# A change to a kernel

A Trainium2 kernel in Tile for eight cores. Each change is traced through the code before it is run; then its result is given, and at the end why.

## The inputs

From the reference program:

~~~python
kernel_name = 'mk_recurrent_d1_jaxref_r4_b42087'
~~~

The reference program's inputs, by name, type and shape, before any split over the cores:

~~~text
L0_attn_hidden_states: bfloat16 [4, 512, 1024]
L0_attn_Wq: bfloat16 [1024, 1024]
L0_attn_Wk: bfloat16 [1024, 1024]
L0_attn_Wv: bfloat16 [1024, 1024]
L0_attn_Wo: bfloat16 [1024, 1024]
L0_ffn_weight: bfloat16 [1024, 1024]
L0_ffn_bias: bfloat16 [1024]
L0_ffn_gate_w: bfloat16 [8, 1024]
L0_ffn_in_channel_scale: bfloat16 [8, 1024]
L0_ffn_out_channel_scale: bfloat16 [8, 1024]
~~~

## The kernel

This version passes the check below.

~~~python
from contextlib import ExitStack
import numpy as np
import ml_dtypes
import concourse.bass as bass
import concourse.tile as tile
from concourse import mybir
from concourse.libnrt import (
    PhysicalAddress,
    get_dma_mask_from_physical,
    logical_to_physical_core_id,
)
BF = mybir.dt.bfloat16
F32 = mybir.dt.float32
ACT = mybir.ActivationFunctionType
ALU = mybir.AluOpType
AX = mybir.AxisListType
POOL = mybir.EngineType.Pool
SP = mybir.EngineType.SP
def input_shard_spec():
    batch = ("core_a", "core_b")
    return {
        "L0_attn_hidden_states": (batch, None, None),
        "L0_attn_Wq": (None, "hbm"),
        "L0_attn_Wk": (None, "hbm"),
        "L0_attn_Wv": (None, "hbm"),
        "L0_attn_Wo": (None, "hbm"),
        "L0_ffn_weight": ("hbm", None),
        "L0_ffn_bias": ("hbm",),
        "L0_ffn_out_channel_scale": (None, "hbm"),
    }
def _tables():
    inv = 1.0 / 10000.0 ** (np.arange(0, 64, 2, dtype=np.float32) / 64)
    ang = np.arange(512, dtype=np.float32)[None, :] * inv[:, None].astype(np.float32)
    cs = np.stack([np.cos(ang), np.sin(ang)], axis=1)
    return np.tile(cs, (4, 1, 1)).astype(ml_dtypes.bfloat16)
def kernel(tc: tile.TileContext, ins: dict, outs: list) -> None:
    nc = tc.nc
    out = outs[0]
    x = ins["L0_attn_hidden_states"]
    cs_dram = nc.inline_tensor(_tables(), name="rot_tables")
    id_dram = nc.inline_tensor(np.eye(128, dtype=ml_dtypes.bfloat16), name="ident128")
    with ExitStack() as st:
        cst = st.enter_context(tc.sbuf_pool(name="cst", bufs=1))
        wk = st.enter_context(tc.sbuf_pool(name="wk", bufs=2))
        pmm = st.enter_context(tc.psum_pool(name="pmm", bufs=2))
        ps_ = st.enter_context(tc.psum_pool(name="ps", bufs=4))
        pt_ = st.enter_context(tc.psum_pool(name="pt", bufs=2))
        peerT = [cst.tile([128, 4, 128], BF, name=f"peerT{q}") for q in range(4)]
        pieces = [(0, 0, 512), (1, 0, 512), (2, 0, 512), (3, 0, 256), (3, 256, 256)]
        gath = [cst.tile([128, 8, n], BF, name=f"gath{i}") for i, (_, _, n) in enumerate(pieces)]
        x_sb = [cst.tile([128, 1024], BF, name=f"x{t}") for t in range(4)]
        Wv = cst.tile([128, 8, 512], BF, name="Wv")
        Wq = cst.tile([128, 8, 512], BF, name="Wq")
        Wk = cst.tile([128, 8, 512], BF, name="Wk")
        Wo_own = cst.tile([128, 4, 512], BF, name="Wo_own")
        Wo_peer = cst.tile([128, 4, 512], BF, name="Wo_peer")
        wt = cst.tile([128, 4, 1024], BF, name="wt")
        gate = cst.tile([8, 1024], BF, name="gate")
        ics4 = cst.tile([128, 1024], BF, name="ics4")
        ocs4 = cst.tile([128, 512], BF, name="ocs4")
        bias_b = cst.tile([128, 512], BF, name="bias_b")
        cs = cst.tile([128, 2, 512], BF, name="cs")
        ident = cst.tile([128, 128], BF, name="ident")
        warm = cst.tile([128, 1], F32, name="warm")
        nc.vector.memset(warm[:], 0.0)
        mhalf = cst.tile([128, 1], F32, name="mhalf")
        nc.vector.memset(mhalf[:], -0.5)
        nc.scalar.activation(warm[:], warm[:], ACT.Exp)
        wz = cst.tile([128, 512], BF, name="wz")
        nc.vector.memset(wz[:], 0.0)
        wps = pmm.tile([128, 512], F32, name="mm")
        for i in range(11):
            nc.tensor.matmul(wps[:], lhsT=wz[:, 0:128], rhs=wz[:], start=True, stop=True)
        def wview(w):
            return w[:, :].rearrange("(k p) c -> p k c", p=128)
        for t in range(4):
            nc.sync.dma_start(x_sb[t][:], x[0, t * 128:(t + 1) * 128, :])
        nc.scalar.dma_start(ident[:], id_dram[:, :])
        nc.scalar.dma_start(gate[:], ins["L0_ffn_gate_w"][:, :])
        for hh in range(2):
            nc.sync.dma_start(Wv[:, hh * 4:hh * 4 + 4, :], wview(ins["L0_attn_Wv"])[:, hh * 4:hh * 4 + 4, :])
        nc.sync.dma_start(Wk[:], wview(ins["L0_attn_Wk"]))
        nc.sync.dma_start(cs[:], cs_dram[:, :, :])
        nc.sync.dma_start(Wq[:], wview(ins["L0_attn_Wq"]))
        for r in range(4):
            nc.sync.dma_start(ics4[32 * r:32 * r + 8, :], ins["L0_ffn_in_channel_scale"][:, :])
            nc.sync.dma_start(ocs4[32 * r:32 * r + 8, :], ins["L0_ffn_out_channel_scale"][:, :])
        nc.sync.dma_start(wt[:], ins["L0_ffn_weight"][:, :].rearrange("(i p) k -> p i k", p=128))
        nc.sync.dma_start(bias_b[:], ins["L0_ffn_bias"][:].rearrange("(a c) -> a c", a=1).broadcast_to([128, 512]))
        pid = nc.sync.partition_id()
        half = nc.sync.snap(pid % 2)
        wo = ins["L0_attn_Wo"]
        nc.sync.dma_start(Wo_own[:], wo[bass.ds(half * 512, 512), :].rearrange("(k p) c -> p k c", p=128))
        nc.sync.dma_start(Wo_peer[:], wo[bass.ds(512 - half * 512, 512), :].rearrange("(k p) c -> p k c", p=128))
        flags = cst.tile([128, 8, 1], F32, name="flags")
        shared = [t[:] for t in peerT] + [t[:] for t in gath] + [flags[:]]
        scope = ExitStack()
        cc = scope.enter_context(tc.collective(replica_groups=[list(range(8))], shared_outs=shared, sems=10))
        vaug = [cst.tile([128, 8, 65], BF, name=f"vaug{t}") for t in range(4)]
        for t in range(4):
            nc.gpsimd.memset(vaug[t][:, :, 64:65], 1.0)
        rtp = cst.tile([128, 4, 4, 32], BF, name="rtp")
        nc.gpsimd.memset(rtp[:], 0.0)
        st.enter_context(tc.manual_schedule(engines={mybir.EngineType.PE}))
        xnT = cst.tile([128, 8, 512], BF, name="xnT")
        xns = {}
        mvs = {}
        def stats(t):
            rs = cst.tile([128, 1], F32, name=f"rs{t}")
            mv = cst.tile([128, 2], F32, name=f"mv{t}")
            if t == 1:
                junk = wk.tile([128, 1024], BF, name="t2")
                nm = cst.tile([128, 1], F32, name="nm")
                nc.scalar.activation(junk[:], x_sb[t][:], ACT.Copy, accum_out=mv[:, 0:1])
                nc.scalar.mul(nm[:], mv[:, 0:1], -1.0 / 1024)
                nc.scalar.activation(junk[:], x_sb[t][:], ACT.Square, bias=nm[:], accum_out=mv[:, 1:2])
                nc.gpsimd.tensor_scalar(rs[:], mv[:, 1:2], 1.0 / 1024, 1e-5, op0=ALU.mult, op1=ALU.add)
                mean = (nm[:], ALU.add)
            else:
                stt = cst.tile([128, 2, 6], F32, name=f"stt{t}")
                nc.vector.bn_stats(stt[:, 0, :], x_sb[t][:, 0:512])
                yield
                nc.vector.bn_stats(stt[:, 1, :], x_sb[t][:, 512:1024])
                nc.vector.bn_aggr(mv[:], stt[:])
                nc.gpsimd.tensor_scalar(rs[:], mv[:, 1:2], 1e-5, None, op0=ALU.add)
                mean = (mv[:, 0:1], ALU.subtract)
            nc.gpsimd.tensor_tensor(rs[:], rs[:], mhalf[:], op=ALU.pow)
            mvs[t] = (mean, rs)
            yield
        def norm(t):
            (mean, op), rs = mvs[t]
            xn = wk.tile([128, 1024], BF, name="raw" if t < 2 else "t1")
            nc.vector.tensor_scalar(xn[:], x_sb[t][:], mean, rs[:], op0=op, op1=ALU.mult)
            xns[t] = xn
        def trans(t):
            pst = ps_.tile([128, 8, 128], BF, name="s")
            for k in range(8):
                nc.tensor.transpose(pst[:, k, :], xns[t][:, k * 128:(k + 1) * 128], ident[:])
            if t < 2:
                nc.scalar.copy(xnT[:, :, t * 128:(t + 1) * 128], pst[:])
            elif t == 2:
                nc.vector.tensor_copy(xnT[:, :, t * 128:(t + 1) * 128], pst[:])
            else:
                nc.vector.tensor_copy(xnT[:, 0:4, t * 128:(t + 1) * 128], pst[:, 0:4, :])
                nc.scalar.copy(xnT[:, 4:8, t * 128:(t + 1) * 128], pst[:, 4:8, :])
        gT = cst.tile([128, 8, 8], BF, name="gT")
        def gate_trans():
            pst = pt_.tile([128, 8, 8], BF, name="t")
            for k in range(8):
                nc.tensor.transpose(pst[:, k, :], gate[:, k * 128:(k + 1) * 128], ident[0:8, 0:8])
            nc.scalar.copy(gT[:], pst[:])
        vmm = {}
        def vproj(t, eng, ks=range(8)):
            if t not in vmm:
                vmm[t] = pmm.tile([128, 512], F32, name="mm")
            mm = vmm[t]
            for k in ks:
                nc.tensor.matmul(mm[:], lhsT=xnT[:, k, t * 128:(t + 1) * 128], rhs=Wv[:, k, :], start=(k == 0), stop=(k == 7))
            if ks[-1] == 7:
                src = mm[:].rearrange("p (h d) -> p h d", d=64)
                if eng == "act":
                    nc.scalar.copy(vaug[t][:, :, 0:64], src)
                else:
                    nc.vector.tensor_copy(vaug[t][:, :, 0:64], src)
        rT4 = cst.tile([128, 512], BF, name="rT4")
        def router_logits():
            lg = pt_.tile([128, 4, 8], F32, name="t")
            for t in range(4):
                for k in range(8):
                    nc.tensor.matmul(lg[:, t, :], lhsT=xnT[:, k, t * 128:(t + 1) * 128], rhs=gT[:, k, :], start=(k == 0), stop=(k == 7))
            mx = cst.tile([128, 4], F32, name="mx")
            nc.vector.tensor_reduce(mx[:], lg[:], axis=AX.X, op=ALU.max)
            ex = cst.tile([128, 4, 8], F32, name="ex")
            nc.vector.tensor_tensor(ex[:], lg[:], mx[:].unsqueeze(2).broadcast_to([128, 4, 8]), op=ALU.subtract)
            nc.scalar.activation(ex[:], ex[:], ACT.Exp)
            sm = cst.tile([128, 4], F32, name="sm")
            nc.vector.tensor_reduce(sm[:], ex[:], axis=AX.X, op=ALU.add)
            nc.vector.reciprocal(sm[:], sm[:])
            nc.vector.tensor_tensor(ex[:], ex[:], sm[:].unsqueeze(2).broadcast_to([128, 4, 8]), op=ALU.mult)
            nc.gpsimd.tensor_copy(rtp[:, :, :, 0:8], ex[:].unsqueeze(2).broadcast_to([128, 4, 4, 8]))
        def router_trans():
            prt = pt_.tile([128, 512], BF, name="t")
            for t in range(4):
                nc.tensor.transpose(prt[:, t * 128:(t + 1) * 128], rtp[:, t, :, :].rearrange("p r e -> p (r e)"), ident[:])
            nc.vector.tensor_copy(rT4[:], prt[:])
        rot = {}
        PT = {}
        raws = {}
        def proj(nm, W, g, e):
            if e == 0:
                raws[nm, g] = wk.tile([128, 2, 512], BF, name="raw")
            raw = raws[nm, g]
            mm = pmm.tile([128, 512], F32, name="mm")
            for k in range(8):
                nc.tensor.matmul(mm[:], lhsT=W[:, k, g * 256 + e:(g + 1) * 256:2], rhs=xnT[:, k, :], start=(k == 0), stop=(k == 7))
            nc.scalar.copy(raw[:, e, :], mm[:])
            if e == 1:
                t1 = wk.tile([128, 2, 512], BF, name="t1")
                t2 = wk.tile([128, 2, 512], BF, name="t2")
                nc.vector.tensor_tensor(t1[:], raw[:], cs[:, 0:1, :].broadcast_to([128, 2, 512]), op=ALU.mult)
                nc.vector.tensor_tensor(t2[:], raw[:], cs[:, 1:2, :].broadcast_to([128, 2, 512]), op=ALU.mult)
                r = cst.tile([128, 2, 512], BF, name=f"rot_{nm}{g}")
                for e_ in range(2):
                    nc.vector.tensor_tensor(r[:, e_, :], t1[:, e_, :], t2[:, 1 - e_, :], op=ALU.add)
                rot[nm, g] = r
        def scores(g, kt):
            N = 512 - kt * 128
            P = cst.tile([128, 4, N], BF, name=f"P{g}{kt}")
            PT[g, kt] = P
            sp = [ps_.tile([128, 512], F32, name="s") for _ in range(4)]
            for e in range(2):
                for h in range(4):
                    rows = slice(32 * h, 32 * h + 32)
                    nc.tensor.matmul(
                        sp[h][:, 0:N],
                        lhsT=rot["k", g][rows, e, kt * 128:(kt + 1) * 128],
                        rhs=rot["q", g][rows, e, kt * 128:512],
                        start=(e == 0), stop=(e == 1), tile_position=(32 * h, 0),
                    )
            for h in range(4):
                nc.scalar.activation(P[:, h, :], sp[h][:, 0:N], ACT.Exp, scale=0.125)
            nc.gpsimd.affine_select(
                P[:, :, 0:128], P[:, :, 0:128], pattern=[[0, 4], [1, 128]],
                compare_op=ALU.is_ge, fill=0.0, base=0, channel_multiplier=-1,
            )
        wbT = cst.tile([128, 8, 512], BF, name="wbT")
        def wsign(i):
            nc.scalar.activation(wt[:, i, :], wt[:, i, :], ACT.Sign)
        def wtrans(i):
            pst = pt_.tile([128, 8, 128], BF, name="t")
            for k in range(8):
                nc.tensor.transpose(pst[:, k, :], wt[:, i, k * 128:(k + 1) * 128], ident[:])
            nc.vector.tensor_copy(wbT[:, :, i * 128:(i + 1) * 128], pst[:])
        xs = cst.tile([128, 8, 512], BF, name="xs")
        def in_scale(q):
            pi = [ps_.tile([128, 512], F32, name="s") for _ in range(4)]
            for r in range(4):
                k = q * 4 + r
                rows = slice(32 * r, 32 * r + 8)
                nc.tensor.matmul(pi[r][:], lhsT=ics4[rows, k * 128:(k + 1) * 128], rhs=rT4[rows, :], start=True, stop=True, tile_position=(32 * r, 0))
            for r in range(4):
                k = q * 4 + r
                if r % 2:
                    nc.scalar.copy(xs[:, k, :], pi[r][:])
                    nc.gpsimd.tensor_tensor(xs[:, k, :], xs[:, k, :], xnT[:, k, :], op=ALU.mult)
                else:
                    nc.vector.tensor_tensor(xs[:, k, :], pi[r][:], xnT[:, k, :], op=ALU.mult)
        osc = cst.tile([128, 4, 512], BF, name="osc")
        def out_scale():
            po = [ps_.tile([128, 512], F32, name="s") for _ in range(4)]
            for t in range(4):
                rows = slice(32 * t, 32 * t + 8)
                nc.tensor.matmul(po[t][:], lhsT=rT4[rows, t * 128:(t + 1) * 128], rhs=ocs4[rows, :], start=True, stop=True, tile_position=(32 * t, 0))
            for t in range(4):
                nc.scalar.copy(osc[:, t, :], po[t][:])
        zz = {}
        fmm = {}
        def ffn(t, c0=0, n=512, ks=range(8)):
            if t not in zz:
                zz[t] = cst.tile([128, 512], F32, name=f"z{t}")
            if (t, c0) not in fmm:
                fmm[t, c0] = pmm.tile([128, 512], F32, name="mm")
            mm = fmm[t, c0]
            for k in ks:
                nc.tensor.matmul(mm[:, 0:n], lhsT=xs[:, k, t * 128:(t + 1) * 128], rhs=wbT[:, k, c0:c0 + n], start=(k == 0), stop=(k == 7))
            if ks[-1] != 7:
                return
            u = wk.tile([128, 512], BF, name="u")
            nc.vector.tensor_tensor(u[:, 0:n], mm[:, 0:n], osc[:, t, c0:c0 + n], op=ALU.mult)
            nc.vector.tensor_tensor(u[:, 0:n], u[:, 0:n], bias_b[:, c0:c0 + n], op=ALU.add)
            th = wk.tile([128, 512], F32, name="th")
            nc.scalar.activation(th[:, 0:n], u[:, 0:n], ACT.Tanh, scale=0.5)
            nc.vector.scalar_tensor_tensor(zz[t][:, c0:c0 + n], th[:, 0:n], 1.0, u[:, 0:n], op0=ALU.add, op1=ALU.mult)
        ats = {}
        aT = [cst.tile([128, 4, 128], BF, name=f"aT{t}") for t in range(4)]
        rc = cst.tile([128, 4, 8, 1], F32, name="rc")
        def av(t, g):
            if t not in ats:
                ats[t] = cst.tile([128, 8, 64], BF, name=f"at{t}")
            at = ats[t]
            pa = pt_.tile([128, 4, 65], F32, name="t")
            for h in range(4):
                for kt in range(t + 1):
                    o = (t - kt) * 128
                    nc.tensor.matmul(pa[:, h, :], lhsT=PT[g, kt][:, h, o:o + 128], rhs=vaug[kt][:, g * 4 + h, :], start=(kt == 0), stop=(kt == t))
            r = rc[:, t, g * 4:g * 4 + 4, :]
            nc.vector.reciprocal(r, pa[:, :, 64:65])
            nc.vector.tensor_tensor(at[:, g * 4:(g + 1) * 4, :], pa[:, :, 0:64], r.broadcast_to([128, 4, 64]), op=ALU.mult)
        def at_trans(t):
            pst = pt_.tile([128, 4, 128], BF, name="t")
            flat = ats[t][:].rearrange("p h d -> p (h d)")
            for i in range(4):
                nc.tensor.transpose(pst[:, i, :], flat[:, i * 128:(i + 1) * 128], ident[:])
            nc.scalar.copy(aT[t][:], pst[:])
        def swap(cc, t):
            for arm in tc.SwitchCoreId([POOL], n=256):
                n4 = arm.node_id_4
                me = arm.pa.phys
                ph = logical_to_physical_core_id(arm.logical ^ 1, n4)
                tgt = PhysicalAddress.from_phys(ph, node_id=n4)
                mask = get_dma_mask_from_physical(me, ph)
                assert mask == 0xFFFF
                cc.remote_dma(
                    peerT[t][:], aT[t][:], remote_sem=cc.sems[t],
                    pid=tgt.pnc, routing_id=tgt.rid, dma_engine_mask=mask,
                )
            cc.wait_inc(cc.sems[t], 16, acquire=[peerT[t][:]])
        off = nc.vector.snap(nc.vector.partition_id() % 2 * 512)
        def oproj(i):
            t, c0, n = pieces[i]
            mm = pmm.tile([128, 512], F32, name="mm")
            for k in range(4):
                nc.tensor.matmul(mm[:, 0:n], lhsT=aT[t][:, k, :], rhs=Wo_own[:, k, c0:c0 + n], start=(k == 0), stop=False)
            for k in range(4):
                nc.tensor.matmul(mm[:, 0:n], lhsT=peerT[t][:, k, :], rhs=Wo_peer[:, k, c0:c0 + n], start=False, stop=(k == 3))
            y = wk.tile([128, 512], BF, name="y")
            nc.vector.scalar_tensor_tensor(y[:, 0:n], mm[:, 0:n], 0.5, zz[t][:, c0:c0 + n], op0=ALU.mult, op1=ALU.mult)
            nc.vector.tensor_tensor(gath[i][:, 0, :], y[:, 0:n], x_sb[t][:, bass.ds(off + c0, n)], op=ALU.add)
        def send(cc, i):
            t, c0, n = pieces[i]
            for arm in tc.SwitchCoreId([POOL, SP], n=256):
                lg_ = arm.logical
                rank = lg_ % 8
                n4 = arm.node_id_4
                base = lg_ - rank
                me = arm.pa.phys
                ph = logical_to_physical_core_id(base, n4)
                tgt = PhysicalAddress.from_phys(ph, node_id=n4)
                if rank:
                    cc.remote_dma(
                        gath[i][:, rank, :], gath[i][:, 0, :], remote_sem=cc.sems[4 + i],
                        pid=tgt.pnc, routing_id=tgt.rid,
                        dma_engine_mask=get_dma_mask_from_physical(me, ph),
                    )
                else:
                    total = sum(
                        bin(get_dma_mask_from_physical(logical_to_physical_core_id(base + r, n4), ph)).count("1")
                        for r in range(1, 8)
                    )
                    cc.wait_inc(cc.sems[4 + i], total, acquire=[gath[i][:, 1:8, :]])
                    if n == 512:
                        nc.sync.dma_start(
                            out[:, t * 128:(t + 1) * 128, :].rearrange("b p c -> p b c"),
                            gath[i][:].rearrange("p (b h) c -> p b (h c)", b=4),
                        )
                    else:
                        for h in range(2):
                            nc.sync.dma_start(
                                out[:, t * 128:(t + 1) * 128, h * 512 + c0:h * 512 + c0 + n].rearrange("b p c -> p b c"),
                                gath[i][:, h:8:2, :],
                            )
        def exact_attention(t):
            n = (t + 1) * 128
            at = ats[t]
            for g in range(2):
                for h in range(4):
                    rows = slice(32 * h, 32 * h + 32)
                    sp = ps_.tile([128, 512], F32, name="s")
                    for e in range(2):
                        nc.tensor.matmul(
                            sp[:, 0:n], lhsT=rot["q", g][rows, e, t * 128:n], rhs=rot["k", g][rows, e, 0:n],
                            start=(e == 0), stop=(e == 1), tile_position=(32 * h, 0),
                        )
                    sl = wk.tile([128, 512], F32, name="th")
                    nc.vector.tensor_copy(sl[:, 0:n], sp[:, 0:n])
                    nc.gpsimd.affine_select(
                        sl[:, t * 128:n], sl[:, t * 128:n], pattern=[[-1, 128]],
                        compare_op=ALU.is_ge, fill=-1e9, base=0, channel_multiplier=1,
                    )
                    m_ = wk.tile([128, 1], F32, name="m_")
                    nc.vector.tensor_reduce(m_[:], sl[:, 0:n], axis=AX.X, op=ALU.max)
                    nc.vector.tensor_scalar(m_[:], m_[:], -0.125, None, op0=ALU.mult)
                    p_ = wk.tile([128, 512], BF, name="p_")
                    nc.scalar.activation(p_[:, 0:n], sl[:, 0:n], ACT.Exp, scale=0.125, bias=m_[:])
                    pst = pt_.tile([128, 4, 128], BF, name="t")
                    for kt in range(t + 1):
                        nc.tensor.transpose(pst[:, kt, :], p_[:, kt * 128:(kt + 1) * 128], ident[:])
                    pT = wk.tile([128, 4, 128], BF, name="pT")
                    nc.vector.tensor_copy(pT[:, 0:t + 1, :], pst[:, 0:t + 1, :])
                    pa = pt_.tile([128, 65], F32, name="t")
                    for kt in range(t + 1):
                        nc.tensor.matmul(pa[:], lhsT=pT[:, kt, :], rhs=vaug[kt][:, g * 4 + h, :], start=(kt == 0), stop=(kt == t))
                    d_ = wk.tile([128, 1], F32, name="d_")
                    nc.vector.reciprocal(d_[:], pa[:, 64:65])
                    nc.vector.tensor_scalar(at[:, g * 4 + h, :], pa[:, 0:64], d_[:], None, op0=ALU.mult)
        ones = cst.tile([128, 1], F32, name="ones")
        nc.vector.memset(ones[:], 1.0)
        def check(cc):
            ok = cst.tile([128, 32], F32, name="ok")
            mine = cst.tile([128, 1], F32, name="mine")
            r = rc[:].rearrange("p t h o -> p (t h o)")
            nc.vector.tensor_scalar(ok[:], r, 1e-25, None, op0=ALU.is_ge)
            nc.vector.scalar_tensor_tensor(ok[:], r, 1e25, ok[:], op0=ALU.is_le, op1=ALU.mult)
            nc.vector.tensor_reduce(mine[:], ok[:], axis=AX.X, op=ALU.min)
            cc.remote_dma_broadcast_einops(flags[:], mine[:], remote_sem=cc.sems[9], repeat="R p f -> S p R f")
            cc.wait_inc(cc.sems[9], 16, acquire=[flags[:]])
        vi = cst.tile([1, 1], mybir.dt.int32, name="vi")
        def verdict():
            mn = cst.tile([128, 1], F32, name="mn")
            nc.vector.tensor_reduce(mn[:], flags[:].rearrange("p r o -> p (r o)"), axis=AX.X, op=ALU.min)
            ps = pt_.tile([1, 1], F32, name="t")
            nc.tensor.matmul(ps[:], lhsT=ones[:], rhs=mn[:], start=True, stop=True)
            nc.vector.tensor_copy(vi[:], ps[:])
        with tc.manual_schedule(engines={mybir.EngineType.DVE, POOL}):
            st_ = [stats(t) for t in range(4)]
            next(st_[0])
            next(st_[0])
            next(st_[2])
            norm(0)
            next(st_[1])
            next(st_[2])
            next(st_[3])
            norm(1)
            next(st_[3])
            norm(2)
            norm(3)
        trans(0)
        vproj(0, "act", range(4))
        trans(1)
        vproj(0, "act", range(4, 8))
        trans(2)
        trans(3)
        gate_trans()
        vproj(1, "act")
        router_logits()
        proj("k", Wk, 0, 0)
        proj("k", Wk, 0, 1)
        router_trans()
        proj("q", Wq, 0, 0)
        in_scale(0)
        wsign(0)
        proj("q", Wq, 0, 1)
        wsign(1)
        out_scale()
        proj("k", Wk, 1, 0)
        wtrans(0)
        in_scale(1)
        wsign(2)
        wtrans(1)
        proj("k", Wk, 1, 1)
        wsign(3)
        wtrans(2)
        scores(0, 0)
        proj("q", Wq, 1, 0)
        wtrans(3)
        scores(0, 1)
        proj("q", Wq, 1, 1)
        scores(0, 2)
        vproj(2, "dve")
        scores(0, 3)
        vproj(3, "dve")
        scores(1, 0)
        av(0, 0)
        av(1, 0)
        ffn(0)
        av(0, 1)
        scores(1, 1)
        at_trans(0)
        swap(cc, 0)
        av(2, 0)
        ffn(1)
        scores(1, 2)
        av(1, 1)
        oproj(0)
        send(cc, 0)
        at_trans(1)
        swap(cc, 1)
        scores(1, 3)
        av(2, 1)
        av(3, 0)
        ffn(2, ks=range(4))
        at_trans(2)
        swap(cc, 2)
        ffn(2, ks=range(4, 8))
        av(3, 1)
        oproj(1)
        send(cc, 1)
        at_trans(3)
        swap(cc, 3)
        check(cc)
        oproj(2)
        send(cc, 2)
        ffn(3, 0, 256)
        ffn(3, 256, 256)
        for i in range(3, 5):
            oproj(i)
            send(cc, i)
        verdict()
        scope.close()
        good = nc.values_load(vi[0:1, 0:1], min_val=0, max_val=128)
        with tc.If(good < 128):
            with tc.collective(replica_groups=[list(range(8))], shared_outs=shared, sems=9) as cc2:
                for t in range(4):
                    exact_attention(t)
                    at_trans(t)
                    swap(cc2, t)
                for i in range(5):
                    oproj(i)
                    send(cc2, i)
~~~

## The check

Each version is built for the chip and then run in the instruction-level simulator with its race detector on. The run must end, and the outputs must be finite and agree with the reference within bounds. A version can fail by a data race, a semaphore race, a deadlock, NaN or inf, wrong values, a read of memory that it has not written, or a refusal by the build. The simulator fills memory that was never written with NaN and refuses most reads of bytes that still belong to an earlier tile. Tile gives a tile its slot at its first write; tiles of one tag take their slots in the order in which the code first writes them, while other ready work may be reordered; a deadlock over slots is found when the kernel is built.

## Change 1, to the kernel above

~~~diff
--- before.py
+++ after.py
@@ -95,7 +95,7 @@
         flags = cst.tile([128, 8, 1], F32, name="flags")
         shared = [t[:] for t in peerT] + [t[:] for t in gath] + [flags[:]]
         scope = ExitStack()
-        cc = scope.enter_context(tc.collective(replica_groups=[list(range(8))], shared_outs=shared, sems=10))
+        cc = scope.enter_context(tc.collective(replica_groups=[list(range(8))], shared_outs=shared, sems=13))
         vaug = [cst.tile([128, 8, 65], BF, name=f"vaug{t}") for t in range(4)]
         for t in range(4):
             nc.gpsimd.memset(vaug[t][:, :, 64:65], 1.0)
@@ -301,7 +301,7 @@
                 mask = get_dma_mask_from_physical(me, ph)
                 assert mask == 0xFFFF
                 cc.remote_dma(
-                    peerT[t][:], aT[t][:], remote_sem=cc.sems[t],
+                    peerT[t][:], aT[t][:], remote_sem=cc.sems[t], local_sem=cc.sems[10],
                     pid=tgt.pnc, routing_id=tgt.rid, dma_engine_mask=mask,
                 )
             cc.wait_inc(cc.sems[t], 16, acquire=[peerT[t][:]])
@@ -327,10 +327,10 @@
                 ph = logical_to_physical_core_id(base, n4)
                 tgt = PhysicalAddress.from_phys(ph, node_id=n4)
                 if rank:
+                    mask = get_dma_mask_from_physical(me, ph)
                     cc.remote_dma(
-                        gath[i][:, rank, :], gath[i][:, 0, :], remote_sem=cc.sems[4 + i],
-                        pid=tgt.pnc, routing_id=tgt.rid,
-                        dma_engine_mask=get_dma_mask_from_physical(me, ph),
+                        gath[i][:, rank, :], gath[i][:, 0, :], remote_sem=cc.sems[4 + i], local_sem=cc.sems[12],
+                        pid=tgt.pnc, routing_id=tgt.rid, dma_engine_mask=mask,
                     )
                 else:
                     total = sum(
@@ -385,16 +385,32 @@
                     nc.vector.tensor_scalar(at[:, g * 4 + h, :], pa[:, 0:64], d_[:], None, op0=ALU.mult)
         ones = cst.tile([128, 1], F32, name="ones")
         nc.vector.memset(ones[:], 1.0)
+        mine = cst.tile([128, 1], F32, name="mine")
         def check(cc):
             ok = cst.tile([128, 32], F32, name="ok")
-            mine = cst.tile([128, 1], F32, name="mine")
             r = rc[:].rearrange("p t h o -> p (t h o)")
             nc.vector.tensor_scalar(ok[:], r, 1e-25, None, op0=ALU.is_ge)
             nc.vector.scalar_tensor_tensor(ok[:], r, 1e25, ok[:], op0=ALU.is_le, op1=ALU.mult)
             nc.vector.tensor_reduce(mine[:], ok[:], axis=AX.X, op=ALU.min)
-            cc.remote_dma_broadcast_einops(flags[:], mine[:], remote_sem=cc.sems[9], repeat="R p f -> S p R f")
+            cc.remote_dma_broadcast_einops(
+                flags[:], mine[:], remote_sem=cc.sems[9], local_sem=cc.sems[11], repeat="R p f -> S p R f")
             cc.wait_inc(cc.sems[9], 16, acquire=[flags[:]])
         vi = cst.tile([1, 1], mybir.dt.int32, name="vi")
+        def sent(cc):
+            cc.wait_inc(cc.sems[10], 64, acquire_for_writing=[a[:] for a in aT], block_collective=True)
+            cc.wait_inc(
+                cc.sems[11], nc.gpsimd.remote_dma_broadcast_local_sem_inc,
+                acquire_for_writing=[mine[:]], block_collective=True,
+            )
+            for arm in tc.SwitchCoreId([POOL], n=256):
+                rank = arm.logical % 8
+                if rank:
+                    ph = logical_to_physical_core_id(arm.logical - rank, arm.node_id_4)
+                    mask = get_dma_mask_from_physical(arm.pa.phys, ph)
+                    cc.wait_inc(
+                        cc.sems[12], len(pieces) * bin(mask).count("1"),
+                        acquire_for_writing=[g[:, 0, :] for g in gath], block_collective=True,
+                    )
         def verdict():
             mn = cst.tile([128, 1], F32, name="mn")
             nc.vector.tensor_reduce(mn[:], flags[:].rearrange("p r o -> p (r o)"), axis=AX.X, op=ALU.min)
@@ -486,10 +502,11 @@
             oproj(i)
             send(cc, i)
         verdict()
+        sent(cc)
         scope.close()
         good = nc.values_load(vi[0:1, 0:1], min_val=0, max_val=128)
         with tc.If(good < 128):
-            with tc.collective(replica_groups=[list(range(8))], shared_outs=shared, sems=9) as cc2:
+            with tc.collective(replica_groups=[list(range(8))], shared_outs=shared, sems=13) as cc2:
                 for t in range(4):
                     exact_attention(t)
                     at_trans(t)
@@ -497,3 +514,5 @@
                 for i in range(5):
                     oproj(i)
                     send(cc2, i)
+                check(cc2)
+                sent(cc2)
~~~

### Trace

1. The hunks in order.
- `sems=10` becomes `sems=13` on the first collective, adding indices 10, 11 and 12.
- `swap` adds `local_sem=cc.sems[10]`, with source `aT[t]`.
- `send` hoists `mask` and adds `local_sem=cc.sems[12]`, with source `gath[i][:, 0, :]`.
- `mine` moves out of `check`, which adds `local_sem=cc.sems[11]`.
- A new `sent(cc)` holds three waits with `acquire_for_writing`.
- `sent(cc)` is called after `verdict()` and before `scope.close()`.
- The second collective goes from `sems=9` to `sems=13`, and gains `check(cc2)` and `sent(cc2)` at its end.

2. Semaphore indices. `swap` uses remote 0..3, `send` uses `4 + i`, which is 4..8, and `check` uses 9. The local ones are 10, 11 and 12. The largest index is 12 and 13 are requested in both collectives. `check(cc2)` needs index 9, which the old `sems=9` could not supply; the new 13 does. No local index coincides with a remote one, so an arriving peer write cannot count toward a local wait. The Trainium skill's overview gives 256 semaphores per core; three more is a small growth.

3. Count on `sems[10]`. `swap(cc, t)` runs for t = 0, 1, 2 and 3, and `assert mask == 0xFFFF` fixes 16 engines each. The remote side waits 16 for the same DMA. If the local side posts one increment per engine, the value goes 16, 32, 48, 64 after each complete transfer, and the wait asks 64. Can a mixture of increments from several DMAs meet it early? The Trainium skill's DMA page warns that two DMAs in flight on one semaphore can satisfy an intermediate threshold before the earlier one landed. Here the threshold equals the whole supply: with one engine of `swap(0)` missing, the maximum is 63. So 64 implies all four are complete, and that suspicion ends on `cc.sems[10], 64`.

4. Count on `sems[12]`. A nonzero rank calls `send` for i = 0..4, each with the mask toward physical core `ph` of rank 0. In `send`, `base = lg_ - rank`; in `sent`, `arm.logical - rank` is the same number, with `rank = arm.logical % 8` in both. For rank 3 of the first group, base is 0 in both places and the mask is identical. The wait is `len(pieces) * bin(mask).count("1")`, five times the popcount: 80 for a 16-bit mask, 40 for an 8-bit one. The receiver's `total` in `send` counts the same popcount per sender, so the units agree. Rank 0 issues no `remote_dma` in `send`, and `if rank:` gives it no wait. The threshold is again the full supply, so no partial mixture meets it.

5. Could the local completion be a fixed 16 rather than the popcount? The Trainium skill says for an ordinary SWDGE copy that all 16 engines post; it does not say what a masked remote DMA posts locally. For `swap` the two readings coincide. For `send` they would differ only when a mask is narrower than 16 bits, and then the fixed count would overshoot the wait rather than starve it. The builder's convention is not printed; the receiver's formula supports the popcount. This stays a small residual risk of an early wait, not a shown failure.

6. Count on `sems[11]`. One broadcast per `check`, and the wait takes `nc.gpsimd.remote_dma_broadcast_local_sem_inc`, a builder attribute. `check(cc)` is called once before `sent(cc)`, and `check(cc2)` once before `sent(cc2)`. One issue is paired with one constant each time. Its numerical value is not printed, but the name states this quantity.

7. Order of the waits against their producers. The outer manual schedule names only PE, so it does not itself fix the order of the Pool instructions of this stretch. Could the 64-wait be placed ahead of `swap(cc, 3)` on Pool and stall for ever? The wait carries `acquire_for_writing=[a[:] for a in aT]`, which names the very bytes the four `remote_dma` calls read, and it is traced after them. The waits and the sends are traced in this order in one collective, so the issue likely precedes the wait. The same order holds for `mine[:]` with the broadcast and `gath[i][:, 0, :]` with the sends.

8. Could the waits close a cycle between cores? A local completion needs the sender's own DMA, and the destination buffers are in `shared_outs` of a collective that has already been entered. Rank 0's Pool waits for pieces 0..4, whose senders depend on `swap` data. The swaps are traced before the corresponding `oproj`, and the local waits sit after all sends. Rank 0 never needs to execute `sent` for another core's `send(4)` to leave. No circular demand appears.

9. Legality of the acquired regions. `aT` and `gath` are SBUF tiles already written by `at_trans` and `oproj`. `gath[i][:, 0, :]` is a slice of one rank row, [128, 512] or [128, 256]. Rank 0's inbound acquire covers `gath[i][:, 1:8, :]`, which is disjoint from row 0. Rank 0's row 0 is also read by its output `dma_start`, an ordinary tracked read. The Pool arm touches no PSUM.

10. `mine`. It is now allocated before `check` in `cst` with one buffer, size unchanged. The first write is `tensor_reduce(mine[:], ...)` and the broadcast reads it under that name. In the second round the same tile is rewritten by `check(cc2)`. Is the first broadcast possibly still reading? `sent(cc)` acquired `mine[:]` on `sems[11]` before `scope.close()`. That closes the write-after-read. The same waits cover `aT` and row 0 of `gath`, rewritten by `at_trans` and `oproj` under `cc2`.

11. `ok` is allocated again in `check(cc2)` under the same tag with one slot. The earlier `ok` has its last reader in the first `tensor_reduce(mine...)`, well before the branch, so the slot can be released. `rc` is untouched by `exact_attention`; its old contents are initialised, and the resulting second flags drive nothing.

12. The second round's write into `flags`. A fast core's second broadcast could reach a slow core still in `verdict()`, which reads `flags`. Both calls lie in different collectives, and `flags[:]` is in `shared` for both; `verdict()` precedes `scope.close()`. Each core reduces the same eight flags to the same `vi`, so all cores enter the branch together or none does. With ordinary inputs `rc` lies inside 1e-25..1e25, the sum is 128, and `good < 128` is false, so the branch is only built, not run.

13. Values. No arithmetic operand changes; `out` is written by the same DMAs with the same waits. The added Pool waits come after the last send, so no earlier neighbour changes its operands.

14. Weighing. The riskiest new access is the shared local semaphore: several DMAs in flight on one counter. It closes because `64` and `len(pieces) * popcount` are complete supplies. The next risk, a wait hoisted above its issue, likely closes on the traced order. What remains is the unseen builder behaviour for local counts and `block_collective`. The forecast is a pass.

Verdict before the run: it passes the check (chance of passing: 80 in 100).

### Result

The version passed the check.

## Why change 1 passed

A near version failed with a semaphore race:

~~~text
concourse.bass_interp.WorkerRaceCondition: Worker process crashed during simulation: 1 (exit code 1), 5 (exit code 1), 6 (exit code 1), 8 (exit code 1)
Worker 1 raised bass_rust.SemaphoreRace: Pool (I-13756) waits for semaphore $111 collective_10_88 >= 96, which can be met by Pool (I-3516) (incremented it to 96) and also by Pool (I-4025) (incremented it to 112): on hardware the wait may pass after either.
(The other workers' errors are in this exception's `raised`, and on stderr.)
~~~

From that version to this one (the hunks that bear on the fault; 3 others are left out):

~~~diff
--- before.py
+++ after.py
@@ -303,8 +302,7 @@
                 assert mask == 0xFFFF
                 cc.remote_dma(
-                    peerT[t][:], aT[t][:], remote_sem=cc.sems[t], local_sem=cc.sems[LOCAL],
+                    peerT[t][:], aT[t][:], remote_sem=cc.sems[t], local_sem=cc.sems[10],
                     pid=tgt.pnc, routing_id=tgt.rid, dma_engine_mask=mask,
                 )
-                cc.wait_inc(cc.sems[LOCAL], 16, acquire_for_writing=[aT[t][:]])
             cc.wait_inc(cc.sems[t], 16, acquire=[peerT[t][:]])
         off = nc.vector.snap(nc.vector.partition_id() % 2 * 512)
@@ -332,8 +330,7 @@
                     mask = get_dma_mask_from_physical(me, ph)
                     cc.remote_dma(
-                        gath[i][:, rank, :], gath[i][:, 0, :], remote_sem=cc.sems[4 + i], local_sem=cc.sems[LOCAL],
+                        gath[i][:, rank, :], gath[i][:, 0, :], remote_sem=cc.sems[4 + i], local_sem=cc.sems[12],
                         pid=tgt.pnc, routing_id=tgt.rid, dma_engine_mask=mask,
                     )
-                    cc.wait_inc(cc.sems[LOCAL], bin(mask).count("1"), acquire_for_writing=[gath[i][:, 0, :]])
                 else:
                     total = sum(
@@ -397,12 +394,22 @@
             nc.vector.tensor_reduce(mine[:], ok[:], axis=AX.X, op=ALU.min)
             cc.remote_dma_broadcast_einops(
-                flags[:], mine[:], remote_sem=cc.sems[9], local_sem=cc.sems[LOCAL], repeat="R p f -> S p R f")
+                flags[:], mine[:], remote_sem=cc.sems[9], local_sem=cc.sems[11], repeat="R p f -> S p R f")
             cc.wait_inc(cc.sems[9], 16, acquire=[flags[:]])
         vi = cst.tile([1, 1], mybir.dt.int32, name="vi")
         def sent(cc):
+            cc.wait_inc(cc.sems[10], 64, acquire_for_writing=[a[:] for a in aT], block_collective=True)
             cc.wait_inc(
-                cc.sems[LOCAL], nc.gpsimd.remote_dma_broadcast_local_sem_inc,
+                cc.sems[11], nc.gpsimd.remote_dma_broadcast_local_sem_inc,
                 acquire_for_writing=[mine[:]], block_collective=True,
             )
+            for arm in tc.SwitchCoreId([POOL], n=256):
+                rank = arm.logical % 8
+                if rank:
+                    ph = logical_to_physical_core_id(arm.logical - rank, arm.node_id_4)
+                    mask = get_dma_mask_from_physical(arm.pa.phys, ph)
+                    cc.wait_inc(
+                        cc.sems[12], len(pieces) * bin(mask).count("1"),
+                        acquire_for_writing=[g[:, 0, :] for g in gath], block_collective=True,
+                    )
         def verdict():
             mn = cst.tile([128, 1], F32, name="mn")
~~~

The weakest place is a local completion semaphore shared by several sends in flight, because a count below the slot's whole supply can be met by more than one of them.

Here each slot carries one kind of send and one final count. `cc.sems[10]` receives four swaps of 16, and its only count is `64`. `cc.sems[11]` receives one broadcast and waits for that broadcast's constant. On a nonzero rank `cc.sems[12]` receives five piece sends and waits for `len(pieces) * bin(mask).count("1")`. Each count is the entire supply, so no later increment can pass it. With `block_collective=True` the counts run as Pool waits before `scope.close()`.

In the near version all three kinds used `cc.sems[LOCAL]`, with a separate count announced after every swap and send. Its message reports a Pool wait for `>= 96` that both I-3516, reaching 96, and I-4025, reaching 112, could meet. That slot therefore took an increment beyond the awaited total. The message does not name the statements. The `wait_inc` calls after each swap and send had no `block_collective=True`, so they themselves executed nothing and did not by themselves hold back the next send on that slot. Splitting the slot and dropping the intermediate counts removes it.

The deciding rule, which the message shows broken: an increment that a wait does not count must be ordered after the wait or after the increments that the wait counts.

On a chip. No chip run of this version is shown, and a pass in the simulator leaves that open.

The trace in hindsight. The forecast was right, and steps 3 and 4 decided it: 4 × 16 = 64, and five times the popcount, are complete supplies.

Step 8 is false in "Rank 0's Pool waits for pieces 0..4". That `wait_inc` has no `block_collective=True`, so it executes nothing itself; the later accesses to `gath[i][:, 1:8, :]`, the output DMAs on `nc.sync`, wait.

Steps 5 and 6 rested on unprinted builder values: what a masked send posts locally, and the broadcast constant. The pass shows the run ended without a race under those counts. Step 12's untaken branch rests on assumed inputs; the fallback is not shown to have run.

To carry over. When local completion semaphores are added to remote sends, check for each slot that every awaited count equals the whole supply at that point, or that something orders the next increment after the wait or after the increments that it counts; give different kinds of send their own slots.
